# GpSimd side of the first-layer batch loop in the raw-Bass two-layer graph kernel: serving the reciprocal roots, then storing and splitting the normalised features

A Trainium2 kernel in raw Bass, reviewed for correctness before it was run.

## The reference

~~~python
import numpy as np
import jax
import jax.numpy as jnp
def _softmax(x, axis=-1):
    return jax.nn.softmax(x, axis=axis)
def _gelu(x):
    return jax.nn.gelu(x, approximate=True)
def _silu(x):
    return jax.nn.silu(x)
def _sigmoid(x):
    return jax.nn.sigmoid(x)
def _layernorm(x, axis=-1, eps=1e-05):
    m = jnp.mean(x, axis=axis, keepdims=True)
    v = jnp.var(x, axis=axis, keepdims=True)
    return (x - m) / jnp.sqrt(v + eps)
def _scatter_add(tgt, idx, src, axis=0):
    return tgt.at[idx].add(src)
def _segment_sum(src, seg, n):
    return jax.ops.segment_sum(src, seg, n)
kernel_name = 'mk_adj_resnorm_d2_adj_r2_a623fd'
def setup_inputs(seed: int=0):
    np.random.seed(seed)
    _w = jnp.asarray
    def _rec_inputs():
        import jax
        import jax.numpy as jnp
        _gk = jax.random.key(seed)
        x = -0.000929 + 1 * jax.random.normal(jax.random.fold_in(_gk, 1), (8192, 64), jnp.float32)
        _a = jax.random.bernoulli(jax.random.fold_in(_gk, 2), 0.000488281, (8192, 8192))
        _a = jnp.logical_or(_a, jnp.swapaxes(_a, -1, -2))
        _a = jnp.logical_or(_a, jnp.eye(8192, dtype=bool))
        _af = _a.astype(jnp.float32)
        adj = _af
        return (x, adj)
    x, adj = _rec_inputs()
    def _L0_gnn_setup():
        import jax, jax.numpy as jnp
        import numpy as np
        N, D_IN, D_OUT = (8192, 64, 64)
        AVG_DEG = 32.0
        L2_EPS = 1e-12
        key = jax.random.key(seed)
        kx, ka, kw, kb = jax.random.split(key, 4)
        X = jax.random.normal(kx, (N, D_IN), dtype=jnp.float32)
        adj = (jax.random.uniform(ka, (N, N)) < AVG_DEG / N).astype(jnp.float32)
        bound = 1.0 / np.sqrt(2 * D_IN)
        W = jax.random.uniform(kw, (2 * D_IN, D_OUT), dtype=jnp.float32, minval=-bound, maxval=bound)
        b = jax.random.uniform(kb, (D_OUT,), dtype=jnp.float32, minval=-bound, maxval=bound)
        return {'X': X, 'adj': adj, 'W': W, 'b': b}
    _L0_gnn_all = _L0_gnn_setup()
    _L0_gnn_in = {k: v for k, v in _L0_gnn_all.items() if k in ('W', 'b')}
    del _L0_gnn_all
    def _L1_gnn_setup():
        import jax, jax.numpy as jnp
        import numpy as np
        N = 8192
        F = 64
        O = 64
        key = jax.random.key(seed)
        k1, k2, k3 = jax.random.split(key, 3)
        features = jax.random.normal(k1, (N, F), dtype=jnp.float32)
        adj = jax.random.uniform(k2, (N, N), dtype=jnp.float32)
        W = jax.random.normal(k3, (O, 2 * F), dtype=jnp.float32)
        return {'features': features, 'adj': adj, 'W': W}
    _L1_gnn_all = _L1_gnn_setup()
    _L1_gnn_in = {k: v for k, v in _L1_gnn_all.items() if k in ('W',)}
    del _L1_gnn_all
    return {'x': x, 'adj': adj, 'L0_gnn_W': _L0_gnn_in['W'], 'L0_gnn_b': _L0_gnn_in['b'], 'L1_gnn_W': _L1_gnn_in['W']}
def reference(x, adj, L0_gnn_W, L0_gnn_b, L1_gnn_W):
    import jax
    import jax.numpy as jnp
    def _L0_gnn_ref(X, adj, W, b):
        import jax, jax.numpy as jnp
        import numpy as np
        N, D_IN, D_OUT = (8192, 64, 64)
        AVG_DEG = 32.0
        L2_EPS = 1e-12
        deg = jnp.clip(jnp.sum(adj, axis=1, keepdims=True) + 1.0, 1.0, None)
        h_neigh = (adj @ X + X) / deg
        concat = jnp.concatenate([X, h_neigh], axis=1)
        z = concat @ W + b
        out = jax.nn.relu(z)
        norm = jnp.linalg.norm(out, axis=1, keepdims=True)
        return out / jnp.maximum(norm, L2_EPS)
    def _L1_gnn_ref(features, adj, W):
        import jax, jax.numpy as jnp
        import numpy as np
        N = 8192
        F = 64
        O = 64
        deg = jnp.sum(adj, axis=1, keepdims=True)
        neigh = adj @ features / (deg + 1.0)
        data = jnp.concatenate([features, neigh], axis=-1)
        return data @ W.T
    x = _layernorm(x + _L0_gnn_ref(x, adj, L0_gnn_W, L0_gnn_b), axis=-1)
    x = _layernorm(x + _L1_gnn_ref(x, adj, L1_gnn_W), axis=-1)
    return x
_drawn_inputs = setup_inputs
def setup_inputs(seed=0):
    import zlib
    import numpy as np
    out = dict(_drawn_inputs(seed))
    spreads = {}
    factors = {'L0_gnn_b': 2.874}
    for name, (base, spread) in spreads.items():
        noise = np.random.default_rng([zlib.crc32(name.encode()), seed]).standard_normal(out[name].shape)
        drawn = base * np.exp(spread * noise) if base else spread * noise
        out[name] = jnp.asarray(drawn.astype(out[name].dtype))
    for name, factor in factors.items():
        out[name] = (out[name] * factor).astype(out[name].dtype)
    return out
~~~

## The kernel before

This version read memory that it had not written, or went out of bounds:

~~~text
RuntimeError: Attempt to read data for sbuf tensor hn_sb (id: 32) accessed memory that's uninitialized
~~~

~~~python
from contextlib import ExitStack
import concourse.bass as bass
from concourse import mybir
F32 = mybir.dt.float32
BF16 = mybir.dt.bfloat16
FP8 = mybir.dt.float8e4
U8 = mybir.dt.uint8
U32 = mybir.dt.uint32
I32 = mybir.dt.int32
ALU = mybir.AluOpType
ACT = mybir.ActivationFunctionType
AX_X = mybir.AxisListType.X
N = 8192
F = 64
P = 128
NB = N // P
CH = 2048
NC = N // CH
CB = CH // P
BR = 4
NBATCH = NB // BR
NQ = 4
QR = NB // NQ
QB = QR // BR
PARTS = 3 * F
ZW = 2 * PARTS + 1
ZP = ZW + 1
BIT = 0x40
BIT4 = 0x40404040
EPS = 1e-5
def low(q):
    return max(0, QR * q - BR)
def plane_base(q):
    return sum(2 * (NB - low(s)) for s in range(q))
class Links:
    def __init__(self, eng, sem):
        self.eng, self.sem, self.base, self.n = eng, sem, 0, 0
    def __call__(self, ins, settle=None):
        self.n += 1
        ins.then_inc(self.sem, 1)
        value = self.base + self.n
        if settle and not isinstance(value, int):
            self.eng.compute_val(value)
            settle(self.eng)
        self.eng.wait_ge(self.sem, value)
    def at(self, base):
        self.base, self.n = base, 0
def gnn_kernel(nc, x, adj, w0, b0, w1, out):
    ctx = ExitStack()
    with ctx:
        def sb(name, shape, dt):
            return ctx.enter_context(nc.sbuf_tensor(name, shape, dt))
        def sem(name):
            return ctx.enter_context(nc.semaphore(name))
        a_in = sb("a_in", [P, NC, CH], F32)
        t_sb = sb("t_sb", [P, 2, NB, P], FP8)
        packed = sb("packed", [P, plane_base(NQ) * P // 4], U32)
        Z = sb("Z", [P, NB, ZP], BF16)
        lower = sb("lower", [P, NB, F], F32)
        xh = sb("xh", [P, NB, F], F32)
        agg = sb("agg", [P, 2, BR, ZW], F32)
        ok_out = sb("ok_out", [P, CH], U8)
        ok = sb("ok", [P, 8 * NC], F32)
        ok_min = sb("ok_min", [P, 8 * NC], F32)
        ok_one = sb("ok_one", [P, 2], F32)
        bad_i = sb("bad_i", [1, 1], I32)
        split_v = lower[:, 0:CB, :]
        split_p = lower[:, CB:2 * CB, :]
        ident_bf = sb("ident_bf", [P, P], BF16)
        ident = sb("ident", [P, P], F32)
        ones_f = sb("ones_f", [P, P], F32)
        w0_sb = sb("w0_sb", [P, F], F32)
        w1_raw = sb("w1_raw", [F, P], F32)
        w1_sb = sb("w1_sb", [P, F], F32)
        b0_sb = sb("b0_sb", [1, F], F32)
        part_sum = sb("part_sum", [P, BR, F], F32)
        nsum = sb("nsum", [P, BR, F], F32)
        cat = sb("cat", [P, BR, 2 * F], F32)
        cat_t = sb("cat_t", [P, BR, P], F32)
        z_sb = sb("z_sb", [P, BR, F], F32)
        y_sb = sb("y_sb", [P, BR, F], F32)
        sq_sb = sb("sq_sb", [P, BR, F], F32)
        hn_sb = sb("hn_sb", [P, BR, F], F32)
        rest = sb("rest", [P, BR, F], F32)
        o_sb = sb("o_sb", [P, 2, BR, F], F32)
        small = sb("small", [P, 8, BR], F32)
        minus_half = sb("minus_half", [P, BR], F32)
        rdeg2 = sb("rdeg2", [P, NB], F32)
        t_ps = [ctx.enter_context(nc.psum_tensor(f"t_ps{i}", [P, CB, P], BF16)) for i in range(2)]
        s_ps = [ctx.enter_context(nc.psum_tensor(f"s_ps{i}", [P, 512], F32)) for i in range(2)]
        c_ps = ctx.enter_context(nc.psum_tensor("c_ps", [P, BR, P], F32))
        z_ps = ctx.enter_context(nc.psum_tensor("z_ps", [P, 512], F32))
        s_in = [sem(f"s_in{c}") for c in range(NC)]
        s_x = [sem(f"s_x{q}") for q in range(NQ)]
        s_w = sem("s_w")
        s_identbf = sem("s_identbf")
        s_w1t = sem("s_w1t")
        s_w1 = sem("s_w1")
        s_xv = sem("s_xv")
        s_xp = sem("s_xp")
        s_tps = sem("s_tps")
        s_tsb = sem("s_tsb")
        s_chk = sem("s_chk")
        s_pack = sem("s_pack")
        s_sum = sem("s_sum")
        s_agg = sem("s_agg")
        s_low = sem("s_low")
        s_feat = sem("s_feat")
        s_mean = sem("s_mean")
        s_catps = sem("s_catps")
        s_catt = sem("s_catt")
        s_zps = sem("s_zps")
        s_z = sem("s_z")
        s_var = sem("s_var")
        s_root = sem("s_root")
        s_hn = sem("s_hn")
        s_h = sem("s_h")
        s_unp = sem("s_unp")
        s_o = sem("s_o")
        s_out = [sem(f"s_out{i}") for i in range(2)]
        s_bad = sem("s_bad")
        s_badps = sem("s_badps")
        s_flag = sem("s_flag")
        s_dve = sem("s_dve")
        s_pool = sem("s_pool")
        out_v = out.rearrange("(e k p) f -> e p k f", k=BR, p=P)
        adj_v = adj.rearrange("(n p) c -> n p c", p=P)
        x_v = x.rearrange("(n p) f -> p n f", p=P)
        a_hi = [a_in[:, c, :].bitcast(BF16).rearrange("p (b two) -> p b two", two=2)[:, :, 1]
                for c in range(NC)]
        def words(ap):
            return ap.rearrange("p b i -> p (b i)").bitcast(U32)
        def plane(q, g, gdyn=None):
            width = (NB - low(q)) * P // 4
            base = plane_base(q) * P // 4
            if gdyn is not None:
                return packed[:, bass.ds(gdyn * width + base, width)]
            return packed[:, base + g * width:base + (g + 1) * width]
        def zone(t, b):
            return t[:, bass.ds(b, BR), :]
        def zdeg(rows):
            return rdeg2[:, bass.ds(rows, BR)]
        g_feat = packed[:, 0:NB * (F + 1)].bitcast(F32).rearrange("p (n f) -> p n f", f=F + 1)
        g_agg = packed[:, NB * (F + 1):2 * NB * (F + 1)].bitcast(F32).rearrange("p (n f) -> p n f", f=F + 1)
        g_t = packed[:, 2 * NB * (F + 1):2 * NB * (F + 1) + 2 * BR * P].bitcast(F32).rearrange(
            "p (s b i) -> p s b i", s=2, i=P)
        GQ = NB // BR
        tf_ps = [t[:, 0:2 * BR, :].rearrange("p b i -> p (b i)").bitcast(F32).rearrange("p (b i) -> p b i", i=P)
                 for t in t_ps]
        g_x = sem("g_x")
        g_in = [sem(f"g_in{c}") for c in range(NC)]
        g_tps = sem("g_tps")
        g_tsb = sem("g_tsb")
        g_use = sem("g_use")
        g_sum = sem("g_sum")
        g_took = sem("g_took")
        g_ready = sem("g_ready")
        g_cat = sem("g_cat")
        g_catps = sem("g_catps")
        g_catt = sem("g_catt")
        g_zps = sem("g_zps")
        g_z = sem("g_z")
        g_var = sem("g_var")
        g_root = sem("g_root")
        g_h = sem("g_h")
        g_o = sem("g_o")
        g_out = sem("g_out")
        s_const = sem("s_const")
        def count(eng, value):
            if not isinstance(value, int):
                eng.compute_val(value)
            return value
        def settle(eng):
            eng.wait_ge(s_const, 1)
        def if_bad(eng, general):
            eng.wait_ge(s_flag, 1)
            verdict = eng.value_load(bad_i[0:1, 0:1], min_val=0, max_val=P)
            with eng.If(verdict != 0):
                for i in range(2):
                    eng.wait_ge(s_out[i], 16 * NBATCH // 2)
                general()
        block = ctx.enter_context(nc.Block())
        @block.sync
        def _(sp):
            def load_row(n, first=False):
                for c in range(NC):
                    if not first:
                        sp.wait_ge(s_tps, (n - 1) * NC + c + 1)
                        sp.wait_ge(s_chk, (n - 1) * NC + c + 1)
                    src = adj_v[0, :, c * CH:(c + 1) * CH] if first else \
                        adj_v[bass.ds(n, 1), :, c * CH:(c + 1) * CH].rearrange("a p c -> (a p) c")
                    sp.dma_start(a_in[:, c, :], src).then_inc(s_in[c], 16)
            load_row(0, first=True)
            with sp.Fori(1, NB) as n:
                load_row(n)
            with sp.Fori(0, NBATCH // 2) as e2:
                for i in range(2):
                    e = e2 * 2 + i
                    sp.wait_ge(s_o, e + 1)
                    sp.dma_start(out_v[bass.ds(e, 1), :, :, :].rearrange("a p k f -> (a p) k f"),
                                 o_sb[:, i, :, :]).then_inc(s_out[i], 16)
            for i in range(2):
                sp.wait_ge(s_out[i], 16 * NBATCH // 2)
            def general_sp():
                sp.dma_start(xh[:, :, :], x_v).then_inc(g_x, 16)
                for layer in range(2):
                    with sp.Fori(0, NB) as n:
                        for c in range(NC):
                            sp.wait_ge(g_tps, n * GQ + layer * NB * GQ)
                            sp.dma_start(a_in[:, c, :], adj_v[bass.ds(n, 1), :, c * CH:(c + 1) * CH]
                                         .rearrange("a p c -> (a p) c")).then_inc(g_in[c], 16)
                with sp.Fori(0, NBATCH) as e:
                    sp.wait_ge(g_o, e + 1)
                    sp.dma_start(out_v[bass.ds(e, 1), :, :, :].rearrange("a p k f -> (a p) k f"),
                                 o_sb[:, 0, :, :]).then_inc(g_out, 16)
                sp.wait_ge(g_out, 16 * NBATCH)
            if_bad(sp, general_sp)
        @block.tensor
        def _(pe):
            def transpose_chunk(n, c):
                pe.wait_ge(s_in[c], 16 * (n + 1))
                t = (n * NC + c)
                if not (isinstance(n, int) and t < 2):
                    pe.wait_ge(s_tsb, t - 1)
                for b in range(CB):
                    last = nc.tensor.transpose(t_ps[c % 2][:, b, :], a_hi[c][:, b * P:(b + 1) * P], ident_bf[:, :])
                last.then_inc(s_tps, 1)
            def sum_chunk(q, n, k, c):
                chunk = count(pe, n * NC + c + 1)
                old = count(pe, n - 1) if c == 0 and not (isinstance(n, int) and n < 2) else None
                settle(pe)
                pe.wait_ge(s_tsb, chunk)
                if q == 0 and isinstance(n, int) and n == 0:
                    if c < 3:
                        pe.wait_ge(s_xv, c + 1)
                    else:
                        pe.wait_ge(s_xp, 1)
                if old is not None:
                    pe.wait_ge(s_agg, old)
                if q > 0 and c == 0 and k == 0:
                    pe.wait_ge(s_h, QB * q - 1)
                for b in range(c * CB, (c + 1) * CB):
                    at = 0 if b < low(q) else PARTS
                    last = nc.tensor.matmul(s_ps[k % 2][:, at:ZW], t_sb[:, k % 2, b, :], Z[:, b, at:ZW],
                                            start=(b == 0), stop=(b == NB - 1))
                if c == NC - 1:
                    last.then_inc(s_sum, 1)
            def transpose_cat(e):
                pe.wait_ge(s_feat, e + 1)
                pe.wait_ge(s_mean, e + 1)
                for k in range(BR):
                    last = nc.tensor.transpose(c_ps[:, k, :], cat[:, k, :], ident[:, :])
                last.then_inc(s_catps, 1)
            def dense_products(w, bias):
                for k in range(BR):
                    last = nc.tensor.matmul(z_ps[:, k * F:(k + 1) * F], cat_t[:, k, :], w[:, :],
                                            start=True, stop=not bias)
                    if bias:
                        last = nc.tensor.matmul(z_ps[:, k * F:(k + 1) * F], ones_f[0:1, :], b0_sb[0:1, :],
                                                start=False, stop=True)
                return last
            def dense(e, w, bias):
                pe.wait_ge(s_catt, e + 1)
                dense_products(w, bias).then_inc(s_zps, 1)
            def body(q, e, first=False):
                chunks = [(k, c) for k in range(BR) for c in range(NC)]
                transpose_chunk(e * BR, 0)
                for i, (k, c) in enumerate(chunks):
                    if i + 1 < len(chunks):
                        k1, c1 = chunks[i + 1]
                        transpose_chunk(e * BR + k1, c1)
                    sum_chunk(q, e * BR + k, k, c)
                    if not first and (k, c) == (1, 1):
                        transpose_cat(e - 1)
                    if not first and (k, c) == (2, 0):
                        dense(e - 1, w0_sb, True)
            def general_pe():
                for layer in range(2):
                    w, bias = ((w0_sb, True), (w1_sb, False))[layer]
                    def transpose_group(n, g):
                        if g % (GQ // NC) == 0:
                            pe.wait_ge(g_in[g * NC // GQ], n * 16 + (layer * NB + 1) * 16)
                        if g >= 2:
                            pe.wait_ge(g_tsb, n * GQ + (layer * NB * GQ + g - 1))
                        for b in range(BR):
                            col = (g * BR + b) * P
                            last = nc.tensor.transpose(tf_ps[g % 2][:, b, :],
                                                       a_in[:, col // CH, col % CH:col % CH + P], ident[:, :])
                        last.then_inc(g_tps, 1)
                    pe.wait_ge(g_ready, layer + 1)
                    with pe.Fori(0, NB) as n:
                        pe.wait_ge(g_tsb, n * GQ + layer * NB * GQ)
                        pe.wait_ge(g_took, n + layer * NB)
                        transpose_group(n, 0)
                        for g in range(GQ):
                            if g + 1 < GQ:
                                transpose_group(n, g + 1)
                            pe.wait_ge(g_tsb, n * GQ + (layer * NB * GQ + g + 1))
                            for b in range(BR):
                                last = nc.tensor.matmul(s_ps[0][:, 0:F + 1], g_t[:, g % 2, b, :],
                                                        g_feat[:, g * BR + b, :],
                                                        start=(g == 0 and b == 0), stop=(g == GQ - 1 and b == BR - 1))
                            last.then_inc(g_use, 1)
                            if g == GQ - 1:
                                pe.wait_ge(g_use, n * GQ + (layer * NB * GQ + GQ))
                                pe.nop().then_inc(g_sum, 1)
                    with pe.Fori(0, NBATCH) as e:
                        b = e + layer * NBATCH
                        pe.wait_ge(g_cat, b * 2 + 2)
                        for k in range(BR):
                            last = nc.tensor.transpose(c_ps[:, k, :], cat[:, k, :], ident[:, :])
                        last.then_inc(g_catps, 1)
                        pe.wait_ge(g_catt, b + 1)
                        dense_products(w, bias).then_inc(g_zps, 1)
            pe.wait_ge(s_const, 1)
            pe.wait_ge(s_identbf, 1)
            pe.wait_ge(s_w, 48)
            nc.tensor.transpose(c_ps[:, 0, 0:F], w1_raw[:, :], ident[0:F, 0:F]).then_inc(s_w1t, 1)
            pe.wait_ge(s_w1, 1)
            body(0, 0, first=True)
            for q in range(NQ):
                with pe.Fori(1 if q == 0 else q * QB, (q + 1) * QB) as e:
                    body(q, e)
            def upper_cols(q, n, k, b0, b1):
                if b0 == low(q):
                    this, old = count(pe, n + 1), count(pe, n + (NB - 1))
                    settle(pe)
                    pe.wait_ge(s_unp, this)
                    pe.wait_ge(s_agg, old)
                for b in range(b0, b1):
                    last = nc.tensor.matmul(s_ps[k % 2][:, 0:PARTS], t_sb[:, k % 2, b, :], Z[:, b, 0:PARTS],
                                            start=(b == low(q)), stop=(b == NB - 1))
                if b1 == NB:
                    last.then_inc(s_sum, 1)
            def upper_body(q, e, first=False):
                for k in range(BR):
                    if not (first and k < 2):
                        upper_cols(q, e * BR + k, k, low(q), NB)
                    if not first and k == 2:
                        transpose_cat(e + NBATCH - 1)
                if not first:
                    dense(e + NBATCH - 1, w1_sb, False)
            pe.wait_ge(s_h, NBATCH - 1)
            upper_cols(0, 0, 0, 0, NB - BR)
            transpose_cat(NBATCH - 1)
            dense(NBATCH - 1, w0_sb, True)
            pe.wait_ge(s_bad, 1)
            nc.tensor.matmul(z_ps[0:1, 256:257], ok_one[:, 1:2], ones_f[:, 0:1], start=True,
                             stop=True).then_inc(s_badps, 1)
            upper_cols(0, 1, 1, 0, NB - BR)
            pe.wait_ge(s_h, NBATCH)
            upper_cols(0, 0, 0, NB - BR, NB)
            upper_cols(0, 1, 1, NB - BR, NB)
            upper_body(0, 0, first=True)
            for q in range(NQ):
                with pe.Fori(1 if q == 0 else q * QB, (q + 1) * QB) as e:
                    upper_body(q, e)
            transpose_cat(2 * NBATCH - 1)
            dense(2 * NBATCH - 1, w1_sb, False)
            if_bad(pe, general_pe)
        @block.scalar
        def _(act):
            for q in range(NQ):
                act.dma_start(xh[:, q * CB:(q + 1) * CB, :], x_v[:, q * CB:(q + 1) * CB, :]).then_inc(s_x[q], 16)
            act.dma_start(w0_sb[:, :], w0[:, :]).then_inc(s_w, 16)
            act.dma_start(w1_raw[:, :], w1[:, :]).then_inc(s_w, 16)
            act.dma_start(b0_sb[0:1, :], b0.unsqueeze(0)).then_inc(s_w, 16)
            act.wait_ge(s_w1t, 1)
            nc.scalar.copy(w1_sb[:, :], c_ps[:, 0, 0:F]).then_inc(s_w1, 1)
            def evacuate(n, k, c):
                chunk = count(act, n * NC + c + 1)
                old = count(act, n - 1) if c == 0 and not (isinstance(n, int) and n < 2) else None
                settle(act)
                act.wait_ge(s_tps, chunk)
                if old is not None:
                    act.wait_ge(s_sum, old)
                    act.wait_ge(s_pack, old)
                nc.scalar.activation(t_sb[:, k % 2, c * CB:(c + 1) * CB, :].rearrange("p b i -> p (b i)"),
                                     t_ps[c % 2][:, :, :].rearrange("p b i -> p (b i)"),
                                     ACT.Copy, scale=2.0, saturate=False).then_inc(s_tsb, 1)
            def take_sums(n, e, slot, k, at, to, free):
                act.wait_ge(s_sum, n + 1)
                if k == 0 and free:
                    act.wait_ge(s_low, e - 1)
                    act.wait_ge(s_mean, e - 1)
                nc.scalar.copy(agg[:, slot, k, at:to], s_ps[k % 2][:, at:to]).then_inc(s_agg, 1)
            def features(e, rows):
                if not (isinstance(e, int) and e == 0):
                    act.wait_ge(s_catps, e)
                nc.scalar.copy(cat[:, :, 0:F], rows).then_inc(s_feat, 1)
            def take_cat(e):
                act.wait_ge(s_catps, e + 1)
                if not (isinstance(e, int) and e == 0):
                    act.wait_ge(s_zps, e)
                nc.scalar.copy(cat_t[:, :, :].rearrange("p k i -> p (k i)"),
                               c_ps[:, :, :].rearrange("p k i -> p (k i)")).then_inc(s_catt, 1)
            def take_z(e, func, read, count):
                act.wait_ge(s_zps, e + 1)
                if not (isinstance(count, int) and count == 0):
                    act.wait_ge(read, count)
                nc.scalar.activation(z_sb[:, :, :].rearrange("p k i -> p (k i)"), z_ps[:, 0:BR * F],
                                     func).then_inc(s_z, 1)
            def body(q, e, par, first=False):
                at = 0 if q else PARTS
                for k in range(BR):
                    for c in range(NC):
                        evacuate(e * BR + k, k, c)
                        if c == 0 and not (first and k == 0):
                            if k == 0:
                                take_sums(e * BR - 1, e - 1, 1 - par, BR - 1, at, ZW, False)
                            else:
                                take_sums(e * BR + k - 1, e, par, k - 1, at, ZW,
                                          not (isinstance(e, int) and e < 2))
                        if first:
                            continue
                        if (k, c) == (0, 1):
                            features(e - 1, zone(xh, (e - 1) * BR))
                        if (k, c) == (1, 3):
                            take_cat(e - 1)
                        if (k, c) == (2, 1):
                            take_z(e - 1, ACT.Relu, s_hn, e - 1)
            def general_act():
                for layer in range(2):
                    with act.Fori(0, NB) as n:
                        for g in range(GQ):
                            act.wait_ge(g_tps, n * GQ + (layer * NB * GQ + g + 1))
                            if g >= 2:
                                act.wait_ge(g_use, n * GQ + (layer * NB * GQ + g - 1))
                            else:
                                act.wait_ge(g_use, n * GQ + layer * NB * GQ)
                            nc.scalar.copy(g_t[:, g % 2, :, :], tf_ps[g % 2]).then_inc(g_tsb, 1)
                    with act.Fori(0, NBATCH) as e:
                        b = e + layer * NBATCH
                        act.wait_ge(g_catps, b + 1)
                        nc.scalar.copy(cat_t[:, :, :], c_ps[:, :, :]).then_inc(g_catt, 1)
                        act.wait_ge(g_zps, b + 1)
                        nc.scalar.activation(z_sb[:, :, :].rearrange("p k i -> p (k i)"), z_ps[:, 0:BR * F],
                                             ACT.Copy if layer else ACT.Relu).then_inc(g_z, 1)
            for q in range(NQ):
                if q == 0:
                    for e in range(QB):
                        body(0, e, e % 2, first=(e == 0))
                else:
                    with act.Fori(q * QB // 2, (q + 1) * QB // 2) as e2:
                        for par in range(2):
                            body(q, e2 * 2 + par, par)
            e = NBATCH - 1
            take_sums(NB - 1, e, e % 2, BR - 1, 0, ZW, False)
            features(e, xh[:, e * BR:(e + 1) * BR, :])
            take_cat(e)
            take_z(e, ACT.Relu, s_hn, e)
            def upper_body(e, par, first=False):
                for k in range(BR):
                    take_sums(NB + e * BR + k, NBATCH + e, par, k, 0, PARTS, True)
                    if k == 2:
                        if not first:
                            take_cat(NBATCH + e - 1)
                        features(NBATCH + e, zone(xh, e * BR))
                if not first:
                    if isinstance(e, int) and e == 1:
                        take_z(NBATCH + e - 1, ACT.Copy, s_hn, NBATCH)
                    else:
                        take_z(NBATCH + e - 1, ACT.Copy, s_o, e - 1)
            upper_body(0, 0, first=True)
            upper_body(1, 1)
            with act.Fori(1, NBATCH // 2) as e2:
                for par in range(2):
                    upper_body(e2 * 2 + par, par)
            take_cat(2 * NBATCH - 1)
            take_z(2 * NBATCH - 1, ACT.Copy, s_o, NBATCH - 1)
            if_bad(act, general_act)
        LINKS1 = 5 + 9
        LINKS2 = 6
        @block.vector
        def _(dve):
            link = Links(dve, s_dve)
            bc = lambda t: t.unsqueeze(2).to_broadcast([P, BR, F])
            for t in s_ps:
                link(nc.vector.memset(t[:, 0:PARTS], 0.0))
            dve.wait_ge(s_const, 1)
            nc.vector.tensor_copy(ident_bf[:, :], ident[:, :]).then_inc(s_identbf, 1)
            link(nc.vector.memset(Z[:, :, 2 * PARTS:ZW], 1.0))
            link(nc.vector.memset(ok_min[:, :], float(CH)))
            for q in range(3):
                dve.wait_ge(s_x[q], 16)
                cols = slice(q * CB, (q + 1) * CB)
                hi, mid, lo = (Z[:, cols, PARTS + i * F:PARTS + (i + 1) * F] for i in range(3))
                link(nc.vector.tensor_copy(hi, xh[:, cols, :]))
                link(nc.vector.tensor_tensor(split_v, xh[:, cols, :], hi, ALU.subtract))
                link(nc.vector.tensor_copy(mid, split_v))
                nc.vector.tensor_tensor(lo, split_v, mid, ALU.subtract).then_inc(s_xv, 1)
            dve.wait_ge(s_xv, 3)
            start = link.n
            def check(n, r8, c):
                dve.wait_ge(s_in[c], 16 * (n + 1))
                if not (isinstance(n, int) and n == 0 and c == 0):
                    dve.wait_ge(s_chk, n * NC + c)
                col = ok[:, r8 * NC + c:r8 * NC + c + 1]
                nc.vector.scalar_tensor_tensor(out=ok_out[:, :], in0=a_in[:, c, :], scalar=1.0, in1=a_in[:, c, :],
                                               op0=ALU.is_equal, op1=ALU.is_equal,
                                               accum_out=col).then_inc(s_chk, 1)
            def pack(q, n, r8, g, gdyn):
                dve.wait_ge(s_tsb, (n + 1) * NC)
                if r8:
                    dve.wait_ge(s_pack, n)
                dst = plane(q, g, gdyn)
                src = words(t_sb[:, r8 % 2, low(q):NB, :])
                shift = (ALU.logical_shift_right, 6 - r8) if r8 < 7 else (ALU.logical_shift_left, 1)
                if r8 == 0:
                    ins = nc.vector.tensor_scalar(dst, src, shift[1], None, shift[0])
                else:
                    ins = nc.vector.scalar_tensor_tensor(out=dst, in0=src, scalar=shift[1], in1=dst,
                                                         op0=shift[0], op1=ALU.bitwise_or)
                ins.then_inc(s_pack, 1)
            def mean1_steps(total, deg, rows, scale):
                link(nc.vector.tensor_scalar(small[:, 0, :], deg, scale, 1.0, ALU.mult, ALU.add))
                link(nc.vector.reciprocal(zdeg(rows), small[:, 0, :]))
                link(nc.vector.tensor_scalar(small[:, 1, :], small[:, 0, :], 1.0, None, ALU.max))
                link(nc.vector.reciprocal(small[:, 2, :], small[:, 1, :]))
                link(nc.vector.scalar_tensor_tensor(out=nsum[:, :, :], in0=total, scalar=scale,
                                                    in1=zone(xh, rows), op0=ALU.mult, op1=ALU.add))
                return nc.vector.tensor_tensor(cat[:, :, F:2 * F], nsum[:, :, :], bc(small[:, 2, :]), ALU.mult)
            def mean1(e, par):
                dve.wait_ge(s_low, e + 1)
                dve.wait_ge(s_feat, e + 1)
                deg = agg[:, par, :, ZW - 1:ZW].rearrange("p k o -> p (k o)")
                mean1_steps(part_sum[:, :, :], deg, e * BR, 0.5).then_inc(s_mean, 1)
            def rsqrt_by_pool(ins, done, out_sem, count):
                ins.then_inc(done, 1)
                dve.wait_ge(out_sem, count)
            def norm_stats(done, out_sem, count):
                link(nc.vector.tensor_reduce(small[:, 5, :], y_sb[:, :, :], AX_X, ALU.add))
                link(nc.vector.tensor_scalar(small[:, 5, :], small[:, 5, :], 1.0 / F, None, ALU.mult))
                link(nc.vector.tensor_tensor(y_sb[:, :, :], y_sb[:, :, :], bc(small[:, 5, :]), ALU.subtract))
                link(nc.vector.tensor_tensor(sq_sb[:, :, :], y_sb[:, :, :], y_sb[:, :, :], ALU.mult))
                link(nc.vector.tensor_reduce(small[:, 6, :], sq_sb[:, :, :], AX_X, ALU.add))
                ins = nc.vector.tensor_scalar(small[:, 6, :], small[:, 6, :], 1.0 / F, EPS, ALU.mult, ALU.add)
                rsqrt_by_pool(ins, done, out_sem, count)
            def finish1_steps(rows, done, out_sem, count):
                link(nc.vector.tensor_tensor(sq_sb[:, :, :], z_sb[:, :, :], z_sb[:, :, :], ALU.mult))
                link(nc.vector.tensor_reduce(small[:, 3, :], sq_sb[:, :, :], AX_X, ALU.add))
                ins = nc.vector.tensor_scalar(small[:, 3, :], small[:, 3, :], 1e-24, None, ALU.max)
                rsqrt_by_pool(ins, done, out_sem, count)
                link(nc.vector.tensor_tensor(y_sb[:, :, :], z_sb[:, :, :], bc(small[:, 4, :]), ALU.mult))
                link(nc.vector.tensor_tensor(y_sb[:, :, :], y_sb[:, :, :], zone(xh, rows), ALU.add))
                norm_stats(done, out_sem, count + 1)
                return nc.vector.tensor_tensor(hn_sb[:, :, :], y_sb[:, :, :], bc(small[:, 7, :]), ALU.mult)
            def finish1(e):
                dve.wait_ge(s_z, e + 1)
                if not (isinstance(e, int) and e == 0):
                    dve.wait_ge(s_h, e)
                finish1_steps(e * BR, s_var, s_root, e * 2 + 1).then_inc(s_hn, 1)
            def body(q, e, par, g, gdyn, first=False):
                for k in range(BR):
                    r8 = par * BR + k
                    for c in range(NC):
                        check(e * BR + k, r8, c)
                        if first:
                            continue
                        if (k, c) == (0, 2):
                            mean1(e - 1, 1 - par)
                        if (k, c) == (2, 2):
                            finish1(e - 1)
                    pack(q, e * BR + k, r8, g, gdyn)
            def fold_ok(e8):
                dve.wait_ge(s_chk, (e8 + 1) * 8 * NC)
                link(nc.vector.tensor_tensor(ok_min[:, :], ok_min[:, :], ok[:, :], ALU.min))
            base = link.n
            link.at(base)
            for e8 in range(2):
                for par in range(2):
                    e = 2 * e8 + par
                    body(0, e, par, e8, None, first=(e == 0))
                fold_ok(e8)
            base += link.n
            for q in range(1, NQ):
                with dve.Fori(0, 2) as i8:
                    link.at(i8 * (2 * LINKS1 + 1) + base)
                    for par in range(2):
                        body(q, i8 * 2 + (q * QB + par), par, None, i8)
                    fold_ok(i8 + 2 * q)
                    assert link.n == 2 * LINKS1 + 1, link.n
                base += 2 * link.n
            link.at(base)
            def unpack(q, n, r8, g, gdyn):
                dve.wait_ge(s_sum, NB + n - 1)
                shift = (ALU.logical_shift_left, 6 - r8) if r8 < 7 else (ALU.logical_shift_right, 1)
                nc.vector.tensor_scalar(words(t_sb[:, r8 % 2, low(q):NB, :]), plane(q, g, gdyn),
                                        shift[1], BIT4, shift[0], ALU.bitwise_and).then_inc(s_unp, 1)
            def mean2(e):
                dve.wait_ge(s_low, e + NBATCH + 1)
                dve.wait_ge(s_catps, e + NBATCH)
                nc.vector.tensor_tensor(cat[:, :, F:2 * F], part_sum[:, :, :], bc(zdeg(e * BR)),
                                        ALU.mult).then_inc(s_mean, 1)
            def finish2_steps(rows, dst, done, out_sem, count):
                link(nc.vector.tensor_tensor(y_sb[:, :, :], z_sb[:, :, :], zone(xh, rows), ALU.add))
                norm_stats(done, out_sem, count)
                return nc.vector.tensor_tensor(dst, y_sb[:, :, :], bc(small[:, 7, :]), ALU.mult)
            def finish2(e, par):
                dve.wait_ge(s_z, e + NBATCH + 1)
                if not (isinstance(e, int) and e < 2):
                    dve.wait_ge(s_out[par], (e - par) * 8)
                finish2_steps(e * BR, o_sb[:, par, :, :], s_var, s_root, e + (2 * NBATCH + 1)).then_inc(s_o, 1)
            dve.wait_ge(s_pack, NB)
            unpack(0, 0, 0, 0, None)
            mean1(NBATCH - 1, 1)
            link(nc.vector.tensor_reduce(ok_one[:, 0:1], ok_min[:, :], AX_X, ALU.min))
            nc.vector.tensor_scalar(ok_one[:, 1:2], ok_one[:, 0:1], float(CH), None, ALU.is_lt).then_inc(s_bad, 1)
            unpack(0, 1, 1, 0, None)
            finish1(NBATCH - 1)
            dve.wait_ge(s_badps, 1)
            nc.vector.tensor_copy(bad_i[0:1, 0:1], z_ps[0:1, 256:257]).then_inc(s_flag, 1)
            def upper_body(q, e, par, g, gdyn, first=-1):
                for k in range(BR):
                    if not (first == 0 and k < 2):
                        unpack(q, e * BR + k, par * BR + k, g, gdyn)
                    if k == 1 and first not in (0, 1):
                        finish2(e - 2, par)
                    if k == 2 and first != 0:
                        mean2(e - 1)
            for e in range(QB):
                upper_body(0, e, e % 2, e // 2, None, first=e)
            base += link.n
            for q in range(1, NQ):
                with dve.Fori(0, 2) as i8:
                    link.at(i8 * (2 * LINKS2) + base)
                    for par in range(2):
                        upper_body(q, i8 * 2 + (q * QB + par), par, None, i8)
                    assert link.n == 2 * LINKS2, link.n
                base += 2 * link.n
            link.at(base)
            finish2(NBATCH - 2, 0)
            mean2(NBATCH - 1)
            finish2(NBATCH - 1, 1)
            base += link.n
            def general_dve():
                gb = base
                for layer in range(2):
                    dve.wait_ge(g_x, 16)
                    if layer:
                        dve.wait_ge(g_h, NBATCH)
                    nc.vector.memset(g_feat[:, :, F:F + 1], 1.0)
                    nc.vector.tensor_copy(g_feat[:, :, 0:F], xh[:, :, :]).then_inc(g_ready, 1)
                    with dve.Fori(0, NB) as n:
                        this = count(dve, n + (layer * NB + 1))
                        settle(dve)
                        dve.wait_ge(g_sum, this)
                        nc.vector.tensor_copy(g_agg[:, bass.ds(n, 1), :].rearrange("p a f -> p (a f)"),
                                              s_ps[0][:, 0:F + 1]).then_inc(g_took, 1)
                    dve.wait_ge(g_took, (layer + 1) * NB)
                    with dve.Fori(0, NBATCH) as e:
                        b = e + layer * NBATCH
                        per = LINKS1 + 1 if layer == 0 else LINKS2
                        link.at(e * per + gb)
                        total = g_agg[:, bass.ds(e * BR, BR), 0:F]
                        deg = g_agg[:, bass.ds(e * BR, BR), F:F + 1].rearrange("p k o -> p (k o)")
                        old = count(dve, b)
                        settle(dve)
                        dve.wait_ge(g_catps, old)
                        nc.vector.tensor_copy(cat[:, :, 0:F], zone(xh, e * BR)).then_inc(g_cat, 1)
                        if layer == 0:
                            mean1_steps(total, deg, e * BR, 1.0).then_inc(g_cat, 1)
                        else:
                            nc.vector.tensor_tensor(cat[:, :, F:2 * F], total, bc(zdeg(e * BR)),
                                                    ALU.mult).then_inc(g_cat, 1)
                        dve.wait_ge(g_z, b + 1)
                        if layer == 0:
                            link(finish1_steps(e * BR, g_var, g_root, e * 2 + 1), settle)
                            nc.vector.tensor_copy(zone(xh, e * BR), hn_sb[:, :, :]).then_inc(g_h, 1)
                        else:
                            dve.wait_ge(g_out, e * 16)
                            finish2_steps(e * BR, o_sb[:, 0, :, :], g_var, g_root, e + (2 * NBATCH + 1)).then_inc(g_o, 1)
                        assert link.n == per, link.n
                    gb += NBATCH * per
            if_bad(dve, general_dve)
        @block.gpsimd
        def _(pool):
            link = Links(pool, s_pool)
            link(nc.gpsimd.memset(ones_f[:, :], 1.0))
            link(nc.gpsimd.memset(minus_half[:, :], -0.5))
            link(nc.gpsimd.memset(ident[:, :], 0.0))
            nc.gpsimd.affine_select(out=ident[:, :], in_=ident[:, :], compare_op=ALU.not_equal, fill=1.0,
                                         base=0, pattern=[[-1, P]], channel_multiplier=1).then_inc(s_const, 1)
            def split(dst, src, tmp, done):
                link(nc.gpsimd.tensor_copy(dst[0], src), settle)
                link(nc.gpsimd.tensor_tensor(tmp, src, dst[0], ALU.subtract), settle)
                link(nc.gpsimd.tensor_copy(dst[1], tmp), settle)
                nc.gpsimd.tensor_tensor(dst[2], tmp, dst[1], ALU.subtract).then_inc(done, 1)
            pool.wait_ge(s_x[3], 16)
            split([Z[:, 3 * CB:, PARTS + i * F:PARTS + (i + 1) * F] for i in range(3)],
                  xh[:, 3 * CB:, :], split_p, s_xp)
            def add_parts(dst, src, extra=None):
                link(nc.gpsimd.tensor_tensor(dst, src[:, :, 0:F], src[:, :, F:2 * F], ALU.add), settle)
                ins = nc.gpsimd.tensor_tensor(dst, dst, src[:, :, 2 * F:3 * F], ALU.add)
                if extra is not None:
                    link(ins, settle)
                    ins = nc.gpsimd.tensor_tensor(dst, dst, extra, ALU.add)
                return ins
            def root(i, wait, count, done):
                pool.wait_ge(wait, count)
                src, dst = ((3, 4), (6, 7))[i]
                nc.gpsimd.tensor_tensor(small[:, dst, :], small[:, src, :], minus_half[:, :],
                                        ALU.pow).then_inc(done, 1)
            def batch1(q, e, par):
                rows, old = count(pool, (e + 1) * BR), count(pool, e)
                settle(pool)
                pool.wait_ge(s_agg, rows)
                if not (isinstance(e, int) and e == 0):
                    pool.wait_ge(s_mean, old)
                if q:
                    link(add_parts(zone(lower, e * BR), agg[:, par, :, 0:PARTS]))
                add_parts(part_sum[:, :, :], agg[:, par, :, PARTS:2 * PARTS]).then_inc(s_low, 1)
                link(nc.gpsimd.tensor_copy(zone(xh, e * BR), hn_sb[:, :, :]))
                split([Z[:, bass.ds(e * BR, BR), i * F:(i + 1) * F] for i in range(3)],
                      hn_sb[:, :, :], rest[:, :, :], s_h)
            def batch2(q, e, par):
                pool.wait_ge(s_agg, (e + 1) * BR + NB)
                pool.wait_ge(s_mean, e + NBATCH)
                add_parts(part_sum[:, :, :], agg[:, par, :, 0:PARTS],
                          zone(lower, e * BR) if q else None).then_inc(s_low, 1)
            base = link.n
            for q in range(NQ):
                with pool.Fori(q * QB // 2, (q + 1) * QB // 2) as e2:
                    links = 7 if q else 5
                    link.at((e2 - q * QB // 2) * (2 * links) + base)
                    for par in range(2):
                        batch1(q, e2 * 2 + par, par)
                    assert link.n == 2 * links, link.n
                base += QB * links
            def root2(e):
                root(1, s_var, e + (2 * NBATCH + 1), s_root)
            link.at(base)
            batch2(0, 0, 0)
            for e in range(1, QB):
                if e > 1:
                    root2(e - 2)
                batch2(0, e, e % 2)
            base += link.n
            for q in range(1, NQ):
                with pool.Fori(0, QB // 2) as i2:
                    link.at(i2 * 4 + base)
                    for par in range(2):
                        e = i2 * 2 + (q * QB + par)
                        root2(e - 2)
                        batch2(q, e, par)
                    assert link.n == 4, link.n
                base += QB * 2
            root2(NBATCH - 2)
            root2(NBATCH - 1)
            def general_pool():
                with pool.Fori(0, NBATCH) as e:
                    root(0, g_var, e * 2 + 1, g_root)
                    root(1, g_var, e * 2 + 2, g_root)
                with pool.Fori(0, NBATCH) as e:
                    root(1, g_var, e + (2 * NBATCH + 1), g_root)
            if_bad(pool, general_pool)
def kernel(**inputs):
    import numpy as _np
    import concourse.bacc as _bacc
    from concourse import mybir as _mybir
    from concourse.bass_utils import run_bass_kernel_spmd as _run
    nc = _bacc.Bacc("TRN2", target_bir_lowering=False, num_devices=1)
    arrays, args = {}, []
    for name in ("x", "adj", "L0_gnn_W", "L0_gnn_b", "L1_gnn_W"):
        a = _np.ascontiguousarray(inputs[name])
        arrays[f"in_{name}"] = a
        args.append(nc.dram_tensor(f"in_{name}", a.shape, _mybir.dt.from_np(a.dtype), kind="ExternalInput").ap())
    res = nc.dram_tensor("out_h", (N, F), _mybir.dt.float32, kind="ExternalOutput").ap()
    gnn_kernel(nc, *args, res)
    r = _run(nc, [arrays], core_ids=[0])
    return r.results[0]["out_h"]
~~~

## The change

The first-layer GpSimd batch step should compute both inverse square roots that VectorE asks for in each batch. It should then wait until VectorE has written the normalised rows before touching `hn_sb`. After that it copies the rows to `xh` and splits them into three bf16 parts in `Z` for the second layer. The first copy also gets the settled form of the link wait that the neighbouring steps already use.

~~~diff
--- before.py
+++ after.py
@@ -709,9 +709,14 @@
                     pool.wait_ge(s_mean, old)
                 if q:
                     link(add_parts(zone(lower, e * BR), agg[:, par, :, 0:PARTS]))
                 add_parts(part_sum[:, :, :], agg[:, par, :, PARTS:2 * PARTS]).then_inc(s_low, 1)
-                link(nc.gpsimd.tensor_copy(zone(xh, e * BR), hn_sb[:, :, :]))
+                root(0, s_var, e * 2 + 1, s_root)
+                root(1, s_var, e * 2 + 2, s_root)
+                done = count(pool, e + 1)
+                settle(pool)
+                pool.wait_ge(s_hn, done)
+                link(nc.gpsimd.tensor_copy(zone(xh, e * BR), hn_sb[:, :, :]), settle)
                 split([Z[:, bass.ds(e * BR, BR), i * F:(i + 1) * F] for i in range(3)],
                       hn_sb[:, :, :], rest[:, :, :], s_h)
             def batch2(q, e, par):
                 pool.wait_ge(s_agg, (e + 1) * BR + NB)
~~~

## The check

The check is the build for the chip, then a run in the instruction-level simulator with its race detector on. The run must end, and the outputs must be finite and agree with the reference within bounds. The ways it can end:

A. it passes
B. a data race: two accesses to the same memory (SBUF, PSUM or DRAM) that nothing orders, a PSUM bank conflict among them
C. a semaphore race: a wait that different increments can meet, or an increment or clear that is not ordered with a wait and can change what the wait sees
D. deadlock or hang: instructions wait on each other for ever, whether the build finds the cycle, the simulator stops, or the run times out
E. NaN or inf turns up in an output or on the way
F. wrong values: finite, but they differ from the reference by more than the check allows
G. a read of memory that was never written or still holds another tile's data, or an access out of bounds
H. the build refuses the kernel: no space, an operand or instruction that the hardware rules do not allow, or a check of the builder such as low-precision accumulation
I. the chip stops the program with an error

## The review, before the run

**Changed handshake.** `finish1(e)` increments `s_var` twice and waits for `s_root` at 2e+1 and 2e+2. GpSimd now answers with `root(0, s_var, e * 2 + 1, s_root)` and `root(1, s_var, e * 2 + 2, s_root)`. After 16 batches both counters stand at 32, and `root2` starts at `e + (2 * NBATCH + 1)` = 33. This is consistent.

**`hn_sb`.** VectorE writes it and increments `s_hn`. GpSimd waits for `s_hn` >= e+1 before the copy. VectorE overwrites it only after `dve.wait_ge(s_h, e)`. The uninitialised read is closed, and so is the reuse.

**`xh` overwrite.** `features(e)`, `mean1(e)` and `finish1(e)` all read the zone first, and `s_feat` followed by `s_hn` orders them before the copy. Safe.

**Link counts.** `batch1` makes 1+1+3 = 5 links, plus 2 for `lower` when q>0. This matches `links = 7 if q else 5`. VectorE has 5+9 = 14 per batch, and `2 * LINKS1 + 1` = 29 matches.

**Deadlock.**
- `batch1(e)` releases `s_low` before it blocks on the roots.
- `finish1(e)` sits in VectorE body e+1 at (2,2). It needs PE's dense at (2,0) and ScalarE's `take_z` at (2,1), and neither needs later GpSimd work.
- PE at q=1 waits for `s_h` >= 3, that is batches 0..2, which finish in body 3.
- At the tail, `mean1(15)` gets `s_low` = 16, `finish1(15)` gets `s_z` = 16, and PE then waits for `s_h` = 16. No cycle.
- In layer 2, `root2(e-2)` before `batch2(e)` matches `finish2(e-2)` at k=1.

**Buffers.**
- `agg` slots are protected by `s_low` and `s_mean` >= e-1.
- `t_sb` is protected by `s_sum` and `s_pack`, later by `s_sum` >= NB+n-1.
- `s_ps` is protected by `s_agg`. The initial memset covers columns 0:192, which are read when q turns 1.
- `o_sb` is protected by `s_out`, with 16 per DMA and threshold (e-par)*8.

**PSUM doubt.** After `dense(15)`, PE writes `z_ps[0:1, 256:257]` behind `s_bad` only, while ScalarE's `take_z(15)` may be reading `z_ps[:, 0:256]`. The bytes are disjoint, but the bank and the first quadrant are shared and nothing orders the two. The Trainium skill's page "PSUM — Partial Sum Buffer" says such accesses collide on the chip even at disjoint columns. This fails only if the detector works per bank.

**Numerics, the place of least trust.** The adjacency is stored as 2.0, not 1.0: `evacuate` uses `scale=2.0`, so the fp8 byte is 0x40. Every product with `t_sb`, and the degree column, is therefore doubled.

Layer 1 corrects this through `mean1_steps(part_sum[:, :, :], deg, e * BR, 0.5)`. The stored reciprocal is 1/(0.5·2·deg + 1) = 1/(deg+1).

Layer 2 unpacks with `BIT4`, so the byte is 0x40 again, and the saved `lower` sums are doubled as well. `mean2` then computes only `part_sum[:, :, :]` times `bc(zdeg(e * BR))`, which is 2·(adj @ h)/(deg+1). No later step halves it: `take_sums`, `take_cat`, the `w1_sb` copy and `take_z` are plain copies, and `split` stores the full h.

The general branch sums the unscaled adjacency with the same `zdeg` and `w1_sb`, so it is right. The fast branch, which binary adjacency takes, differs from it by two in the neighbour half.

Size of the error: a row has about nine links including itself, so the neighbour mean has a norm of about 8·3/10 = 2.4 against 8 for the row. With W of unit variance, the doubled term adds an error of about 2.4 to values of spread about 8.4. The final layer norm does not remove it, leaving errors near 0.3 on outputs of unit scale. Everything stays finite.

**Build.** Tensor shapes and space are unchanged. SBUF use is about 202 KiB per partition and all eight PSUM banks are taken. The earlier version already reached the simulator.

Chances: A 9%, B 17%, C 2%, D 4%, E 1%, F 63%, G 2%, H 1%, I 1%.

Forecast: F.

## The result

The version failed with a data race.

~~~text
PsumBankConflict: PSUM bank conflict (core 0): Activation READ(z_ps) and the earlier PE WRITE(z_ps) both use PSUM bank 7, partitions 0-31, and nothing orders them: the earlier instruction is PE instruction #8446 and engine Activation is only synchronized with PE instructions through #8445. Two engines may not access one 2048-byte PSUM bank within the same 32-partition quadrant at the same time, reads included and whether or not their bytes overlap (here partitions 0-0 on PE and 0-127 on Activation): the bank is one single-ported RAM per partition and the hardware does not arbitrate. On trn2 the NEFF runs to completion and NRT reports TRAINIUM_NC_ERROR_TYPE_PSUM_COLLISION (NRT_EXEC_COMPLETED_WITH_ERR, code 1004), a colliding read can return corrupted data and a colliding Activation or DVE write is mostly dropped; measured for every pairing of a PE write, an Activation read or write and a DVE read or write in one block, clean across quadrants and across banks. Order the two with a semaphore wait, or put them on different banks. (neuron-cc's scheduler fences such pairs, in a pass concourse does not run; Tile serializes the accesses to each PSUM bank.)
Prior Instruction I-3580 :  PE Matmult wait:S[s_bad]>=1 out=[dt.float32@z_ps_set+256:[[512, 1], [1, 1]]] in=[dt.float32@ones_f_set:[[128, 128], [1, 1]], dt.float32@ok_one_set+1:[[2, 128], [1, 1]]] start_tensor_calc=True stop_tensor_calc=True tile_size=(128, 32) tile_position=(0, 0)  update:S[s_badps]++1
Current Instruction I-6293 : ACT Activation wait:S[s_hn]>=15 out=[dt.float32@z_sb_set:[[256, 128], [1, 256]]] in=[dt.float32@z_ps_set:[[512, 128], [1, 256]], 0, 1, 0] func=ActivationFunctionType.Relu  update:S[s_z]++1
~~~

## The repair

A later version passed the same check. Against the failing version:

~~~diff
--- before.py
+++ after.py
@@ -345,7 +345,7 @@
             transpose_cat(NBATCH - 1)
             dense(NBATCH - 1, w0_sb, True)
             pe.wait_ge(s_bad, 1)
-            nc.tensor.matmul(z_ps[0:1, 256:257], ok_one[:, 1:2], ones_f[:, 0:1], start=True,
+            nc.tensor.matmul(c_ps[0:1, 0, 0:1], ok_one[:, 1:2], ones_f[:, 0:1], start=True,
                              stop=True).then_inc(s_badps, 1)
             upper_cols(0, 1, 1, 0, NB - BR)
             pe.wait_ge(s_h, NBATCH)
@@ -590,8 +590,9 @@
             def mean2(e):
                 dve.wait_ge(s_low, e + NBATCH + 1)
                 dve.wait_ge(s_catps, e + NBATCH)
-                nc.vector.tensor_tensor(cat[:, :, F:2 * F], part_sum[:, :, :], bc(zdeg(e * BR)),
-                                        ALU.mult).then_inc(s_mean, 1)
+                nc.vector.scalar_tensor_tensor(out=cat[:, :, F:2 * F], in0=part_sum[:, :, :], scalar=0.5,
+                                               in1=bc(zdeg(e * BR)), op0=ALU.mult,
+                                               op1=ALU.mult).then_inc(s_mean, 1)
             def finish2_steps(rows, dst, done, out_sem, count):
                 link(nc.vector.tensor_tensor(y_sb[:, :, :], z_sb[:, :, :], zone(xh, rows), ALU.add))
                 norm_stats(done, out_sem, count)
@@ -609,7 +610,7 @@
             unpack(0, 1, 1, 0, None)
             finish1(NBATCH - 1)
             dve.wait_ge(s_badps, 1)
-            nc.vector.tensor_copy(bad_i[0:1, 0:1], z_ps[0:1, 256:257]).then_inc(s_flag, 1)
+            nc.vector.tensor_copy(bad_i[0:1, 0:1], c_ps[0:1, 0, 0:1]).then_inc(s_flag, 1)
             def upper_body(q, e, par, g, gdyn, first=-1):
                 for k in range(BR):
                     if not (first == 0 and k < 2):
~~~

## Which parts matter

Each of these was run through the same check:

- only the part of the repair at lines 348 to 348 (from `nc.tensor.matmul(z_ps[0:1, 256:257], ok_one[:, 1:2], ones_f[:, 0:1], s`) of the failing version: read memory that it had not written, or went out of bounds ("RuntimeError: Attempt to read data for psum tensor z_ps (id: 6) accessed memory that's uninitialized")
- only the part of the repair at lines 593 to 594 (from `nc.vector.tensor_tensor(cat[:, :, F:2 * F], part_sum[:, :, :], bc(zdeg`) of the failing version: failed with a data race, as before
- only the part of the repair at lines 612 to 612 (from `nc.vector.tensor_copy(bad_i[0:1, 0:1], z_ps[0:1, 256:257]).then_inc(s_`) of the failing version: failed with a data race, as before
- the repair without its part at lines 348 to 348 (from `nc.tensor.matmul(z_ps[0:1, 256:257], ok_one[:, 1:2], ones_f[:, 0:1], s`) of the failing version: failed with a data race, as before
- the repair without its part at lines 593 to 594 (from `nc.vector.tensor_tensor(cat[:, :, F:2 * F], part_sum[:, :, :], bc(zdeg`) of the failing version: gave wrong values ("output 0 (8192, 64): relative error 2.510e-01 (under 2e-2 is asked for); farthest at (1343, 46): 0.22266051173210144 for 1.6630609035491943")
- the repair without its part at lines 612 to 612 (from `nc.vector.tensor_copy(bad_i[0:1, 0:1], z_ps[0:1, 256:257]).then_inc(s_`) of the failing version: read memory that it had not written, or went out of bounds ("RuntimeError: Attempt to read data for psum tensor z_ps (id: 6) accessed memory that's uninitialized")

## Why

The fault is a pair of accesses to one PSUM bank. PE ends the first layer with these lines:

~~~python
dense(NBATCH - 1, w0_sb, True)
pe.wait_ge(s_bad, 1)
nc.tensor.matmul(z_ps[0:1, 256:257], ok_one[:, 1:2], ones_f[:, 0:1], start=True,
                 stop=True).then_inc(s_badps, 1)
~~~

`z_ps` is declared as `[P, 512]` in F32, which is exactly one 2 KiB bank. `dense(15)` fills columns 0:256, and its last matmul raises `s_zps` to 16. That increment releases `take_z(15)` on ScalarE, which reads `z_ps[:, 0:BR * F]` on all 128 partitions. The next PE matmul writes one element at column 256 of partition 0, in the same bank and the same first quadrant.

The waits on the two sides do not order these accesses:
- `take_z(15)` waits for `s_zps` >= 16 and `s_hn` >= 15. Both say nothing about the flag matmul.
- The flag matmul waits for `s_bad`. VectorE posts that after `mean1(NBATCH - 1, 1)`, which itself precedes `take_cat(15)` and `take_z(15)` in the chain.
- The first later PE wait that implies `take_z(15)` is done is `pe.wait_ge(s_h, NBATCH)`, two lines further down.

The message agrees. ScalarE is synchronised with PE through #8445 and the flag matmul is #8446. The printed instructions carry `S[s_bad]>=1` and `S[s_hn]>=15`.

The changed GpSimd lines do not touch this bank. Both conflicting lines stand in the version before, which stopped earlier on the uninitialised read of `hn_sb`.

**The repair.** Line 348 moves the flag product to `c_ps[0:1, 0, 0:1]`. This orders the accesses, so it is a cure and does not only silence the check. ScalarE reads `c_ps` in `take_cat(15)` and then raises `s_catt` to 16. `dense(15)` waits for that value, and the flag matmul follows it on PE. The next PE write to `c_ps` is `transpose_cat(16)`. It needs `s_mean` >= 17, from `mean2(0)`, which VectorE reaches after copying the flag.

Line 612 makes VectorE read the new place. It does not cure the race, but line 348 needs it. With line 348 alone, and with the repair lacking line 612, VectorE reads `z_ps` column 256, which nothing has written, and the check stops there. With line 612 alone, or with everything except line 348, the race stays.

Lines 593 to 594 have nothing to do with the race; alone they leave it as before. They remove a second fault that the race hid. `scale=2.0` in `evacuate` and `BIT4` in `unpack` make every adjacency entry of 1 a 2.0. `mean1` halves the sums and `mean2` did not, so the second layer's neighbour mean was doubled. Without those lines the run gives wrong values, with relative error 2.510e-01 where under 2e-2 is asked for.

The evidence does not settle how long the two accesses would overlap in real time. The general branch gets no run that shows it.

## On a chip

It can do harm on a chip. The Trainium skill's page "PSUM — Partial Sum Buffer" reports that a TensorE write and a ScalarE read in one bank and quadrant, disjoint columns included, raise `PSUM_COLLISION` with status 1004, and that colliding reads mostly return wrong data, so `z_sb` for the last first-layer batch could be corrupted. No chip run of this kernel is shown, and whether a one-column write meets the read depends on timing.

## The review in hindsight

The review named the cause and chose another letter. Its "PSUM doubt" paragraph gives the two instructions, the shared bank and quadrant, and "nothing orders the two". It then wrote "This fails only if the detector works per bank" and gave B 17%. The page it cited in that same paragraph states the hazard by bank and quadrant, so byte-disjointness was no reason to expect a pass.

The second slip is one of order. The doubled neighbour mean was real: the run without lines 593 to 594 fails on values, and the estimate of errors near 0.3 sits close to the measured 2.510e-01. But values are compared only once the run has ended, while the two `z_ps` accesses meet between the layers. With both faults present, the race had to come first if the detector saw it at all. The open question about the detector therefore decided between B and F. Outcome B in the list of endings names "a PSUM bank conflict among them", which, with the rule on the page, pointed to a detector that works per bank.

The checks of the changed GpSimd handshake, the root counts and the link counts were right. No run shown fails there.

## What to carry to other kernels

When a small result is parked in spare columns of a PSUM bank, check its ordering by bank and 32-partition quadrant, against every engine that touches the bank, not by bytes. A semaphore raised by one matmul does not cover the next matmul on the same engine. When a scratch location moves, move its writer and its reader together. When two faults are found, ask which one the check meets first: a race met in mid-run hides wrong values at the end.
